# A change to a kernel

A Trainium2 kernel in raw Bass. Each change is traced through the code before it is run; then its result is given, and at the end why.

## The inputs

From the reference program:

~~~python
kernel_name = 'mk_sandwich_d1_jaxref_r4_17c95f'
~~~

The reference program's inputs, by name, type and shape:

~~~text
L0_attn_hidden_states: float32 [2, 2048, 256]
L0_attn_Wq: float32 [256, 256]
L0_attn_bq: float32 [256]
L0_attn_Wk: float32 [256, 256]
L0_attn_bk: float32 [256]
L0_attn_Wv: float32 [256, 256]
L0_attn_bv: float32 [256]
L0_attn_Wo: float32 [768, 256]
L0_attn_bo: float32 [256]
L0_attn_Wg: float32 [256, 3]
L0_attn_bg: float32 [3]
L0_attn_Wc: float32 [1024, 256]
L0_attn_bc: float32 [256]
L0_attn_Ws: float32 [256, 1]
L0_attn_bs: float32 [1]
L0_ffn_wqkv: float32 [2, 256, 1536]
L0_ffn_q_scale: float32 [2, 64]
L0_ffn_k_scale: float32 [2, 64]
L0_ffn_wo: float32 [2, 512, 256]
L0_ffn_ln_g: float32 [2, 256]
L0_ffn_ln_b: float32 [2, 256]
L0_ffn_w1: float32 [2, 256, 1364]
L0_ffn_b1: float32 [2, 1364]
L0_ffn_w2: float32 [2, 682, 256]
L0_ffn_b2: float32 [2, 256]
~~~

## The kernel

This version passes the check below. Parts that the changes do not touch are left out, as marked.

~~~python
from contextlib import ExitStack
import numpy as np
import concourse.bass as bass
from concourse import mybir
ALU = mybir.AluOpType
ACT = mybir.ActivationFunctionType
F32 = mybir.dt.float32
F32R = mybir.dt.float32r
AX_X = mybir.AxisListType.X
P = 128
B, N, D = 2, 2048, 256
DC = D // P
NB = B * N // P
BPB = N // P
GB = 4
NG = NB // GB
GPB = NG // B
GT = GB * P
RATIO, SEL, WIN = 4, 128, 64
NCOMP = N // RATIO
SCALE = 0.25
WK = WIN + WIN // 2
UT = 4 * WIN + WIN // 2
SPREAD = 112
LATE = 2
ROUNDS = SEL // 8
SEGS = 4
NCOM = B * (NCOMP // P)
MADE = 23
BO_GROUPS = (1, 2, 3, 5, 6, 7)
DEPTH, HEADS, DH = 2, 8, 64
INNER = HEADS * DH
QK_SCALE = 8.0
HID = 682
FC = 6
# ... lines 36 to 41 left out
MARK = -3.4e38
# ... lines 43 to 46 left out
def hs_slot(t):
    return t + t // BPB
def build(nc, x0, Wq, bq, Wk, bk, Wv, bv, Wo, bo, Wg, bg, Wc, bc, Ws, bs,
          wqkv, q_scale, k_scale, wo, ln_g, ln_b, w1, b1, w2, b2, rope_base, out):
    with ExitStack() as ctx:
        base = [(nc.sbuf_base + 63) // 64 * 64]
        def place(name, shape, dt=F32):
            size = 4 * int(np.prod(shape[1:]))
            at = base[0]
            base[0] += (size + 31) // 32 * 32
            assert base[0] <= nc.sbuf_top, (name, base[0])
            return nc.alloc_sbuf_tensor_at(name, shape, dt, offset=at)
# ... lines 59 to 64 stand in the diff
        mask_tab = place("mask_tab", [P, 2, P])
        mask_odd = place("mask_odd", [P, 2, P])
        mask_even = place("mask_even", [P, 2, P])
        neg_half = place("neg_half", [P, 16])
        warm = place("warm", [P, 1])
# ... lines 70 to 72 left out
        stage0_base = base[0]
        rope_at = base[0]
        rope = place("rope", [P, BPB, 2, 2, DH])
        wqkv_at = base[0]
# ... lines 77 to 110 left out
        base[0] = rope_at
# ... lines 112 to 115 left out
        base[0] = work_base
# ... lines 117 to 120 left out
        base[0] = wqkv_at
# ... lines 122 to 128 left out
        base[0] = stage0_base
        xnT = place("xnT", [P, DC, B * N])
# ... lines 131 to 133 left out
        wc_sb = place("wc_sb", [P, RATIO * DC, D])
# ... lines 135 to 137 left out
        bqkc_sb = place("bqkc_sb", [P, 3, DC])
        bo_bc = place("bo_bc", [P, D])
        iota1 = place("iota1", [P, P])
        gate = place("gate", [P, NB, 3])
        gsum = place("gsum", [P, NB])
        mask_win = place("mask_win", [P, WK])
        wp_sb = place("wp_sb", [P, 3, DC, D])
        bp_bc = place("bp_bc", [P, 3, D])
        bv_col = place("bv_col", [P, DC])
        after_const = base[0]
        base[0] = max(after_const, work_base)
# ... lines 149 to 165 left out
        base[0] = after_const
# ... lines 167 to 171 left out
        tokT = place("tokT", [P, DC, NCOMP])
        qTc = place("qTc", [P, DC, NCOMP])
        kTc = place("kTc", [P, DC, NCOMP])
        vc = place("vc", [P, NCOMP // P, D])
        pc = place("pc", [P, 2, NCOMP])
        pTc = place("pTc", [P, 2, NCOMP // P, P])
        c_max = place("c_max", [P, NCOM + B, 4])
        co = place("co", [P, NCOM, D])
        tokS = place("tokS", [P, B, DC, P])
        qS = place("qS", [P, B, DC, P])
        kS = place("kS", [P, B, DC, P])
        vS = place("vS", [P, B, D])
        sc_col = place("sc_col", [P, NB])
        sc_row = place("sc_row", [NB, P])
# ... lines 186 to 191 stand in the diff
        count = place("count", [NB, 2, P])
        before_me = place("before_me", [NB, 4])
        rank = place("rank", [NB, 3, P])
# ... lines 195 to 200 stand in the diff
        consts_ready = sem("consts_ready")
        phase_done = sem("phase_done")
        waited = sem("waited")
        HIDDEN = (0, 1, 2, 3, 6, 7, 4, 5)
        EXPED = (0, 1, 2, 3, 6, 4, 7, 5)
# ... lines 206 to 222 left out
        def settle(eng):
            eng.sem_inc(waited, 1)
# ... lines 225 to 234 left out
        w_qk = sem("w_qk")
# ... lines 236 to 247 left out
        x1_made = sem("x1_made")
        x1_stats = sem("x1_stats")
        x1_aggr = sem("x1_aggr")
        x1_step = sem("x1_step")
        x1_root = sem("x1_root")
# ... lines 253 to 258 stand in the diff
        row_made = sem("row_made")
        seg_moved = sem("seg_moved")
        counted = sem("counted")
        ranked = sem("ranked")
        x1_stored = sem("x1_stored")
        hs_moved = sem("hs_moved")
        gate_step = sem("gate_step")
        gate_exp = sem("gate_exp")
# ... lines 267 to 280 left out
        topk_step = sem("topk_step")
        tok_ps = sem("tok_ps")
        tok_ready = sem("tok_ready")
        com_qk_ps = sem("com_qk_ps")
        com_qk = sem("com_qk")
        com_v_ps = sem("com_v_ps")
        com_v = sem("com_v")
        com_s = sem("com_s")
        com_m = sem("com_m")
        com_nm = sem("com_nm")
        com_e = sem("com_e")
        com_f = sem("com_f")
        com_pt_ps = sem("com_pt_ps")
# ... lines 294 to 301 stand in the diff
        bo_added = sem("bo_added")
        raw_attn = sem("raw_attn")
        raw_ffn = sem("raw_ffn")
        split_hi = sem("split_hi")
        wo_loaded = sem("wo_loaded")
        ffn_loaded = sem("ffn_loaded")
        ffn_split = sem("ffn_split")
        sc_made = sem("sc_made")
# ... lines 310 to 384 left out
        def _(sp):
# ... lines 386 to 410 left out
            sp.dma_start(wc_sb[:], Wc.rearrange("(c p) n -> p c n", p=P)).then_inc(w_loaded, 16)
            for g in range(4, NG):
                load_x(g)
            sp.dma_start(wq_sb[:], Wq.rearrange("(c p) n -> p c n", p=P)).then_inc(w_qk, 16)
            sp.dma_start(wk_sb[:], Wk.rearrange("(c p) n -> p c n", p=P)).then_inc(w_qk, 16)
            for i, v in enumerate((bq, bk, bc)):
                sp.dma_start(bqkc_sb[:, i], col(v)).then_inc(w_qk, 16)
            sp.dma_start(bo_bc[:], row_bc(bo)).then_inc(w_qk, 16)
            for started in (v_ready, win_add, x_attn, x_ffn, nT_ps, nT_lo, *out_stored):
                sp.sem_inc(started, 1)
            sp.wait_ge(row_made, 1)
# ... lines 422 to 428 stand in the diff
            end_phase(sp, 1)
            arrive(sp)
            sp.dma_start(wo_sb[:], wo[0].rearrange("(c p) n -> p c n", p=P)).then_inc(wo_loaded, 16)
            for g in range(4):
                sp.dma_start(x0_in[:, g], group_of(x0_b, g)).then_inc(x0_loaded[g], 16)
# ... lines 434 to 438 left out
            def move_group(g):
                sp.wait_ge(x_made, GB * (g + 1))
                shift_down(hs_attn, g * GB + g // GPB, x_sb[:, g * GB:(g + 1) * GB, P:D], GB, hs_moved)
# ... lines 442 to 512 left out
        def _(pool):
# ... lines 514 to 526 left out
            for g in range(NG):
                some = slice(g * GB, (g + 1) * GB)
# ... lines 529 to 538 left out
            pool.affine_select(out=order_tab[:, 0], in_=order_tab[:, 0], compare_op=ALU.is_gt, fill=0.0, base=0,
                               pattern=[[1, NB]], channel_multiplier=-1).then_inc(sc_made, 1)
            pool.affine_select(out=order_tab[:, 1, 0:BPB], in_=order_tab[:, 1, 0:BPB], compare_op=ALU.is_gt, fill=0.0, base=BPB,
                               pattern=[[0, BPB]], channel_multiplier=-1).then_inc(sc_made, 1)
            pool.affine_select(out=order_tab[:, 1, BPB:NB], in_=order_tab[:, 1, BPB:NB], compare_op=ALU.is_ge, fill=0.0, base=-BPB,
                               pattern=[[0, BPB]], channel_multiplier=1).then_inc(sc_made, 1)
            pool.affine_select(out=mask_tab[:, 1], in_=mask_tab[:, 1], compare_op=ALU.is_ge, fill=BIG, base=0,
                               pattern=[[1, P]], channel_multiplier=-1).then_inc(sc_made, 1)
            pool.affine_select(out=mask_even[:, 0], in_=mask_even[:, 0], compare_op=ALU.is_ge, fill=BIG, base=0,
                               pattern=[[-1, P]], channel_multiplier=1).then_inc(sc_made, 1)
            pool.affine_select(out=mask_win[0:WIN], in_=mask_win[0:WIN], compare_op=ALU.is_gt, fill=-BIG, base=WIN,
                               pattern=[[-1, WK]], channel_multiplier=0).then_inc(sc_made, 1)
            pool.wait_ge(sc_made, 16)
            pool.affine_select(out=order_tab[:, 0, BPB:NB], in_=order_tab[:, 0, BPB:NB], compare_op=ALU.is_ge, fill=0.0, base=-BPB,
                               pattern=[[0, BPB]], channel_multiplier=1).then_inc(sc_made, 1)
            pool.affine_select(out=mask_win[WIN:P], in_=mask_win[WIN:P], compare_op=ALU.is_ge, fill=-BIG, base=-WIN // 2,
                               pattern=[[1, WK]], channel_multiplier=0).then_inc(sc_made, 1)
            pool.wait_ge(sc_made, 18)
# ... lines 557 to 566 stand in the diff
            settle(pool)
            for g in BO_GROUPS:
                some = slice(g * GB, (g + 1) * GB)
                pool.tensor_tensor(x_sb[:, some, :], x_sb[:, some, :], bo_bc[:, None, :].broadcast_to([P, GB, D]), ALU.add).then_inc(bo_added, 1)
            await_phase(pool, 1)
            def sum_scales(g):
# ... lines 573 to 577 left out
                pool.tensor_scalar(m_t[:, 0], var, 1.0 + 1e-5, 4e-11, ALU.mult, ALU.add).then_inc(m_step, 1)
# ... lines 579 to 581 left out
                pool.tensor_tensor(m_t[:, 1], m_mv[:, i, :, 0], m_scale[:, i], ALU.mult).then_inc(m_step, 1)
# ... lines 583 to 737 left out
        @block.scalar
        def _(act):
            act.wait_ge(consts_ready, 1)
            act.activation(warm[:], warm[:], ACT.Exp).then_inc(gate_exp, 1)
            def turned_out(g):
# ... lines 743 to 748 stand in the diff
            def qk_out(b):
                for i, (dst, first) in enumerate(((qTc, 4), (kTc, 2 * (1 - b)))):
                    for m in range(DC):
                        act.wait_ge(com_qk_ps, 4 * b + 2 * i + m + 1)
                        act.activation(dst[:, m], bank[:, first + m], ACT.Identity, bias=bqkc_sb[:, i, m:m + 1]).then_inc(com_qk, 1)
            def com_exp(n):
# ... lines 755 to 757 left out
                act.activation(pc[:, n % 2, 0:t_of(n)], bank[:, 4 + n % 2, 0:t_of(n)], ACT.Exp, bias=c_max[:, n, 1:2], scale=SCALE,
                               accum_out=c_max[:, n, 2:3]).then_inc(com_e, 1)
            def com_turned(n):
# ... lines 761 to 763 left out
                act.activation(pTc[:, n % 2, 0:t_of(n) // P], bank[:, 2 + n % 2, 0:t_of(n)].rearrange("p (k q) -> p k q", q=P),
                               ACT.Copy).then_inc(com_pt, 1)
# ... lines 766 to 768 left out
            act.activation(bv_rep[:], bv_col[:, :, None].broadcast_to([P, DC, P]), ACT.Copy).then_inc(wp_ready, 1)
            act.wait_ge(wp_ps, 1)
            act.activation(wvT[:], bank[:, 6].rearrange("p (c m) -> p c m", c=DC), ACT.Copy).then_inc(wp_ready, 1)
            turned_out(2)
            for i in range(3):
                act.wait_ge(wp_ps, 2 + i)
                act.activation(wp_sb[:, i], bank[:, 4 + i].rearrange("p (c n) -> p c n", c=DC), ACT.Copy).then_inc(wp_ready, 1)
            act.wait_ge(wp_ps, 5)
            act.activation(bp_bc[:, 0:2], bank[:, 2].rearrange("p (c n) -> p c n", c=2), ACT.Copy).then_inc(wp_ready, 1)
            act.activation(bp_bc[:, 2], bank[:, 3, 0:D], ACT.Copy).then_inc(wp_ready, 1)
# ... lines 779 to 789 stand in the diff
            com_exp(2)
            com_turned(1)
            com_exp(3)
            tok_out(1, 0)
            com_turned(2)
# ... lines 795 to 815 stand in the diff
                com_turned(NCOM + b)
            end_phase(act, 1)
            def unit_out(k):
                h, u = divmod(k, 4)
# ... lines 820 to 823 left out
                if u < DC:
                    act.activation(qTw[:, h % 2, m, :, 0, :], bank[:, k % 2, 0:4 * WIN].rearrange("p (j t) -> p j t", t=WIN),
                                   ACT.Identity, bias=bqkc_sb[:, 0, m:m + 1])
                    act.activation(qTw[:, h % 2, m, :, 1, :], bank[:, k % 2, WIN // 2:UT].rearrange("p (j t) -> p j t", t=WIN),
                                   ACT.Identity, bias=bqkc_sb[:, 0, m:m + 1]).then_inc(win_qk, 1)
                else:
                    act.activation(kTw[:, h % 2, m], bank[:, k % 2, 0:UT], ACT.Identity, bias=bqkc_sb[:, 1, m:m + 1]).then_inc(win_qk, 1)
# ... lines 831 to 839 left out
            def norm_sum(b):
# ... lines 841 to 844 left out
                act.activation(xs_st[:, r], x_sb[:, b, :], ACT.Identity, bias=m_shift[:, g % 2, r:r + 1],
                               scale=m_scale[:, g % 2, r:r + 1]).then_inc(m_norm, 1)
            def norm_x1(b):
                g, r = divmod(b, GB)
                act.wait_ge(x1_root, g + 1)
                act.activation(x_sb[:, b, :], x0_in[:, g % 4, r], ACT.Identity, bias=f_shift[:, g % 2, r:r + 1],
                               scale=f_r[:, g % 2, r:r + 1]).then_inc(x_made, 1)
# ... lines 852 to 874 left out
            for lay in range(DEPTH):
# ... lines 876 to 1051 left out
                def norm_hi(n, half):
                    for c in range(DC):
                        act.wait_ge(nT_ps, 1 + n + 1)
                        act.activation(h_hi[:, half, c], bank[:, 6 + c], ACT.Identity, bias=ln_gb[:, 1, c:c + 1],
                                       scale=ln_gb[:, 0, c:c + 1]).then_inc(nT_hi, 1)
                def norm_apply(n, g):
# ... lines 1058 to 1060 left out
                    for b in range(GB):
                        t = g * GB + b
                        for c, src in enumerate((x_sb[:, t, 0:P], hs_ffn[:, t + t // BPB, :])):
                            act.activation(hn[:, b, c * P:(c + 1) * P], src, ACT.Identity, bias=n_shift[:, b:b + 1],
                                           scale=rstd[:, b:b + 1]).then_inc(n_norm, 1)
                def last_norm(g, i, load):
# ... lines 1067 to 1070 left out
                    for b in range(GB):
                        act.activation(f_y[:, i, b], x_sb[:, g * GB + b, :], ACT.Identity, bias=l_shift[:, i, b:b + 1],
                                       scale=f_rstd[:, i, b:b + 1]).then_inc(f_norm, 1)
# ... lines 1074 to 1076 left out
                def group(u, i, first, before):
                    g = u * 2 + i
                    k = lay * NG + g
                    for j in range(FC):
# ... lines 1081 to 1095 left out
                        if i == 0 and j == 5 and lay + 1 < DEPTH:
                            act.wait_ge(raw_attn, 16 * (lay + 2))
                            act.activation(wqkv_hi[:, :, bass.ds(u * SHARE, SHARE)], raw[:, 0:2, bass.ds(u * SHARE, SHARE)],
                                           ACT.Copy).then_inc(split_hi, 1)
# ... lines 1100 to 1105 left out
                if not last:
                    act.activation(warm[:], warm[:], ACT.Exp).then_inc(gate_exp, 1)
                    end_phase(act, 4 + 2 * lay)
                else:
                    last_norm(NG - 1, 1, NG // 2)
        @block.tensor
        def _(pe):
            pe.wait_ge(consts_ready, 1)
            def turn(g):
# ... lines 1115 to 1121 stand in the diff
            def marks(g):
                pe.wait_ge(xnT_ready, 2 * (g + 1))
                for t in range(g * GB, (g + 1) * GB):
                    for c in range(DC):
                        mm = pe.matmul(bank[:, 7, 4 * t:4 * t + 4], xnT[:, c, t * P:(t + 1) * P], wsg_sb[:, c], start=(c == 0), stop=(c == DC - 1))
                mm.then_inc(sg_ps, 1)
# ... lines 1128 to 1135 stand in the diff
            def com_qk_of(b, i):
                w_sb, first = ((wq_sb, 4), (wk_sb, 2 * (1 - b)))[i]
                for m in range(DC):
                    for c in range(DC):
                        mm = pe.matmul(bank[:, first + m], w_sb[:, c, m * P:(m + 1) * P], tokT[:, c], start=(c == 0), stop=(c == DC - 1))
                    mm.then_inc(com_qk_ps, 1)
            def com_values(b):
                for kb in range(NCOMP // P):
                    for c in range(DC):
                        mm = pe.matmul(bank[:, 6 + kb // 2, (kb % 2) * D:(kb % 2 + 1) * D], tokT[:, c, kb * P:(kb + 1) * P], wp_sb[:, 0, c],
                                       start=(c == 0), stop=(c == DC - 1))
                mm.then_inc(com_v_ps, 1)
# ... lines 1148 to 1155 stand in the diff
                    pe.wait_ge(com_qk, 4 * (b + 1))
                    qT_of, kT_of = [qTc[:, c, qb * P:(qb + 1) * P] for c in range(DC)], [kTc[:, c] for c in range(DC)]
                if n >= 2:
                    pe.wait_ge(com_e, n - 1)
                for c in range(DC):
                    mm = pe.matmul(bank[:, 4 + n % 2, 0:t_of(n)], qT_of[c], kT_of[c], start=(c == 0), stop=(c == DC - 1))
                mm.then_inc(com_s, 1)
            def com_turn(n):
                pe.wait_ge(com_e, n + 1)
                if n >= 2:
                    pe.wait_ge(com_pt, n - 1)
                for kb in range(t_of(n) // P):
                    tr = pe.transpose(bank[:, 2 + n % 2, kb * P:(kb + 1) * P], pc[:, n % 2, kb * P:(kb + 1) * P], ident[:])
                tr.then_inc(com_pt_ps, 1)
            def com_out(n):
                pe.wait_ge(com_pt, n + 1)
                pe.wait_ge(com_v, n // (NCOMP // P) + 1 if n < NCOM else B + n - NCOM + 1)
                if n >= 2:
                    pe.wait_ge(com_add, n - 1)
                last = t_of(n) // P - 1
                for kb in range(last + 1):
                    v_of = vc[:, kb] if n < NCOM else vS[:, n - NCOM]
                    mm = pe.matmul(bank[:, 6 + n % 2, 0:D], pTc[:, n % 2, kb], v_of, start=(kb == 0), stop=(kb == last))
                mm.then_inc(com_o, 1)
            def select(b):
                pe.wait_ge(sel_made, b + 1)
                for m in range(DC):
                    for c in range(BPB):
                        mm = pe.matmul(bank[:, b, m * P:(m + 1) * P], x_sb[:, b * BPB + c, m * P:(m + 1) * P], sel_m[:, b, c],
                                       start=(c == 0), stop=(c == BPB - 1))
# ... lines 1186 to 1201 stand in the diff
            pe.wait_ge(w_small, 16 * 4)
            marks(0)
            pe.wait_ge(w_prep, 16 * 3)
            for c in range(DC):
                for m in range(DC):
                    tr = pe.transpose(bank[:, 6, (c * DC + m) * P:(c * DC + m + 1) * P], wv_sb[:, m, c * P:(c + 1) * P], ident[:])
            tr.then_inc(wp_ps, 1)
            turn(2)
            marks(1)
            pe.wait_ge(wp_ready, 2)
            for i in range(3):
                for m in range(DC):
                    for c in range(DC):
                        mm = pe.matmul(bank[:, 4 + i, m * D:(m + 1) * D], wvT[:, c, m * P:(m + 1) * P], wo3_sb[:, i * DC + c],
                                       start=(c == 0), stop=(c == DC - 1))
                mm.then_inc(wp_ps, 1)
            for i in range(3):
                for c in range(DC):
                    mm = pe.matmul(bank[:, 2 + i // 2, (i % 2) * D:(i % 2 + 1) * D], bv_rep[:, c], wo3_sb[:, i * DC + c],
                                   start=(c == 0), stop=(c == DC - 1))
            mm.then_inc(wp_ps, 1)
# ... lines 1223 to 1259 stand in the diff
            com_out(2)
            com_turn(3)
            com_out(3)
            pe.wait_ge(tok_ready, 4)
            pe.wait_ge(com_e, 4)
            com_qk_of(1, 0)
            com_qk_of(1, 1)
# ... lines 1267 to 1295 stand in the diff
                com_out(NCOM + b)
            end_phase(pe, 1)
            def token(j):
                return j // BPB * N + j % BPB * WIN
            def unit(k):
                h, u = divmod(k, 4)
                m = u % DC
                w_sb = (wq_sb, wk_sb)[u // DC]
                if k >= 2:
                    pe.wait_ge(win_qk, k - 1)
                for c in range(DC):
                    mm = pe.matmul(bank[:, k % 2, 0:UT], w_sb[:, c, m * P:(m + 1) * P], xnT[:, c, token(4 * h):token(4 * h) + UT],
                                   start=(c == 0), stop=(c == DC - 1))
                mm.then_inc(win_qk_ps, 1)
            def win_values(j):
                if j >= 2:
                    pe.wait_ge(win_v, j - 1)
                for c in range(DC):
                    mm = pe.matmul(bank[0:WK, 2 + j % 2, 0:D], xnT[:, c, token(j):token(j) + WK], wp_sb[:, 2, c], start=(c == 0), stop=(c == DC - 1))
                mm.then_inc(win_v_ps, 1)
            def win_scores(j):
# ... lines 1317 to 1320 left out
                for m in range(DC):
                    mm = pe.matmul(bank[:, 5, 0:WK], qTw[:, i, m, s].rearrange("p a b -> p (a b)"), kTw[:, i, m, s * WIN:s * WIN + WK],
# ... lines 1323 to 1349 left out
            for lay in range(DEPTH):
# ... lines 1351 to 1378 left out
                def project(b, to, done):
# ... lines 1380 to 1409 left out
                    for c in range(DC):
                        pe.matmul(bank[:, to], hT_hi[:, c], wqkv_hi[:, c, cols], start=(c == 0), stop=False)
                        pe.matmul(bank[:, to], hT_hi[:, c], wqkv_lo[:, c, cols], start=False, stop=False)
                        mm = pe.matmul(bank[:, to], hT_lo[:, c], wqkv_hi[:, c, cols], start=False, stop=(c == DC - 1))
# ... lines 1414 to 1434 left out
                def scores(b, part):
# ... lines 1436 to 1475 left out
                    for j in (2 * part, 2 * part + 1):
                        for e in range(2):
                            rows64 = slice(e * DH, (e + 1) * DH)
                            mm = pe.matmul(bank[:, 3 + e, (j % 2) * 2 * P:(j % 2 + 1) * 2 * P], qT[rows64, j],
# ... lines 1480 to 1530 left out
                def values(b, j):
# ... lines 1532 to 1555 left out
                    for c in range(2):
                        for e in range(2):
                            h = 2 * j + e
                            mm = pe.matmul(bank[e * DH:(e + 1) * DH, 7, j * P:(j + 1) * P], v_sb[:, c, h * DH:(h + 1) * DH],
# ... lines 1560 to 1605 left out
                def up(k, j, half, fresh):
# ... lines 1607 to 1613 left out
                    for i, (to, first, n) in enumerate(groups):
# ... lines 1615 to 1617 left out
                        for c in range(DC):
                            pe.matmul(to, w1_hi[:, c, cols], h_hi[:, half, c], start=(c == 0), stop=False)
                            pe.matmul(to, w1_lo[:, c, cols], h_hi[:, half, c], start=False, stop=False)
                            mm = pe.matmul(to, w1_hi[:, c, cols], h_lo[:, half, c], start=False, stop=(c == DC - 1))
                        mm.then_inc((g_ps, a_ps)[i], 1)
                def down(k, j):
# ... lines 1624 to 1627 left out
                    for i in range(GB):
# ... lines 1629 to 1632 left out
                        mm = pe.matmul(to, act_lo[0:w, j % 3, tok], w2_hi[0:w, j], start=False, stop=(j == FC - 1), skip_group_check=True)
# ... lines 1634 to 1662 left out
        def _(dve):
            def x_moments(g):
                dve.wait_ge(x0_loaded[g % 4], 16 * (g // 4 + 1))
                for t in range(g * GB, (g + 1) * GB):
                    dve.bn_stats(l_bst[:, t], x_sb[:, t, :]).then_inc(l_stat_step, 1)
# ... lines 1668 to 1671 left out
            def x_norm(g):
                dve.wait_ge(l_rs, g + 1)
                for t in range(g * GB, (g + 1) * GB):
                    dve.tensor_scalar(x_sb[:, t, :], x_sb[:, t, :], l_mv[:, t, 0:1], l_rstd[:, t:t + 1], ALU.subtract, ALU.mult).then_inc(l_norm, 1)
            def seg_round(r):
                if r == 0:
                    dve.wait_ge(seg_moved, 16)
                else:
                    dve.wait_ge(topk_step, 2 * r)
                dve.max(cand[:, 8 * r:8 * r + 8], seg[:]).then_inc(topk_step, 1)
# ... lines 1682 to 1696 stand in the diff
                    topk.pop(0)()
            def com_values(b):
                dve.wait_ge(com_v_ps, b + 1)
                dve.tensor_tensor(vc[:], bank[:, 6:8].rearrange("p a (k d) -> p (a k) d", d=D),
                                  bp_bc[:, 0][:, None, :].broadcast_to([P, NCOMP // P, D]), ALU.add).then_inc(com_v, 1)
            def com_peak(n):
                dve.wait_ge(com_s, n + 1)
                dve.tensor_reduce(c_max[:, n, 0:1], bank[:, 4 + n % 2, 0:t_of(n)], AX_X, ALU.max).then_inc(com_m, 1)
                dve.wait_ge(com_m, n + 1)
                dve.tensor_scalar(c_max[:, n, 1:2], c_max[:, n, 0:1], -SCALE, None, ALU.mult).then_inc(com_nm, 1)
            def com_weight(n):
                dve.wait_ge(com_e, n + 1)
                dve.reciprocal(c_max[:, n, 3:4], c_max[:, n, 2:3]).then_inc(com_f, 1)
                dve.wait_ge(com_f, 2 * n + 1)
                if n < NCOM:
                    b, qb = divmod(n, NCOMP // P)
                    g_of = gate[:, b * BPB + qb, 0:1]
# ... lines 1714 to 1734 left out
            dve.tensor_tensor(sc_col[:], sg[:, :, 0], bsg_bc[:, 0:1].broadcast_to([P, NB]), ALU.add).then_inc(sg_made, 1)
            dve.tensor_tensor(gate[:], sg[:, :, 1:4], bsg_bc[:, None, 1:4].broadcast_to([P, NB, 3]), ALU.add).then_inc(sg_made, 1)
            dve.wait_ge(row_ps, 1)
            dve.tensor_copy(sc_row[:], bank[0:NB, 0, 0:P]).then_inc(row_made, 1)
            dve.wait_ge(gate_exp, 2)
            dve.tensor_scalar(gate[:], gate[:], 1.0, None, ALU.add).then_inc(gate_step, 1)
            dve.wait_ge(gate_step, 1)
            dve.reciprocal(gate[:], gate[:]).then_inc(gate_step, 1)
            dve.wait_ge(gate_step, 2)
            dve.tensor_reduce(gsum[:], gate[:], AX_X, ALU.add).then_inc(gate_step, 1)
            dve.wait_ge(gate_step, 3)
            dve.tensor_scalar(gsum[:], gsum[:], 1e-6, None, ALU.add).then_inc(gate_step, 1)
            dve.wait_ge(gate_step, 4)
            dve.reciprocal(gsum[:], gsum[:]).then_inc(gate_step, 1)
# ... lines 1749 to 1829 stand in the diff
                com_result(NCOM + b)
            end_phase(dve, 1)
            def win_values(j):
                dve.wait_ge(win_v_ps, j + 1)
                if j >= 2:
                    dve.wait_ge(win_o, j - 1)
                dve.tensor_tensor(vw[0:WK, j % 2], bank[0:WK, 2 + j % 2, 0:D], bp_bc[0:WK, 2, :], ALU.add).then_inc(win_v, 1)
            def win_hide(j):
# ... lines 1838 to 1840 left out
                dve.tensor_tensor_reduce(pw[:, j % 2], bank[:, 5, 0:WK], mask_win[:], -SCALE, 3e38, ALU.add, ALU.min, w_max[:, j % 4, 0:1]).then_inc(win_m, 1)
# ... lines 1842 to 2253 left out
    base = (half + 0.4 * DH).astype(np.float64) / (1.4 * DH)
    scale = base[None, :] ** (((t - N // 2) / 64.0).astype(np.float64))[:, None]
# ... lines 2256 to 2273 left out
~~~

## The check

Each version is built for the chip and then run in the instruction-level simulator with its race detector on. The run must end, and the outputs must be finite and agree with the reference within bounds. A version can fail by a data race, a semaphore race, a deadlock, NaN or inf, wrong values, a read of memory that it has not written, or a refusal by the build. The simulator fills memory that was never written with NaN and refuses most reads of bytes that still belong to an earlier tile.

## Change 1, to the kernel above

~~~diff
--- before.py
+++ after.py
@@ -59,6 +59,7 @@
         def sem(name):
             return ctx.enter_context(nc.semaphore(name))
         x_sb = place("x_sb", [P, NB, D])
+        hs_at = base[0]
         hs_attn = place("hs_attn", [P, NB + B, P])
         hs_ffn = place("hs_ffn", [P, NB + B, P])
         ident = place("ident", [P, P])
@@ -186,6 +187,7 @@
         seg = place("seg", [B * SEGS, N // SEGS])
         cand = place("cand", [B * SEGS, SEL])
         final = place("final", [B, SEGS * SEL])
+        merged = place("merged", [B, SEGS * SEL // 2])
         top8 = place("top8", [B, 8])
         cutoff = place("cutoff", [NB, 1])
         above = place("above", [NB, 2, P])
@@ -195,6 +197,9 @@
         place_row = place("place_row", [NB, P])
         place_col = place("place_col", [P, NB])
         order_tab = place("order_tab", [NB, 2, NB])
+        base[0] = hs_at
+        xr_sb = place("xr_sb", [P, DC, B, RATIO, NCOMP])
+        assert base[0] <= hs_at + 8 * (NB + B) * P
         sel_m = raw[:].rearrange("p a n -> p (a n)")[:, 0:B * BPB * P].rearrange("p (b c n) -> p b c n", b=B, c=BPB)
         bank = ctx.enter_context(nc.psum_tensor("bank", [P, 8, 512], F32))
         x1_dram = nc.dram_tensor("x1_scratch", [NB, P, D], F32, kind="Internal").ap()
@@ -253,6 +258,7 @@
         x_made = sem("x_made")
         xnT_ps = sem("xnT_ps")
         xnT_ready = sem("xnT_ready")
+        xr_ready = sem("xr_ready")
         sg_ps = sem("sg_ps")
         sg_made = sem("sg_made")
         row_ps = sem("row_ps")
@@ -294,8 +300,7 @@
         com_pt = sem("com_pt")
         sel_made = sem("sel_made")
         sel_qk_ps = sem("sel_qk_ps")
-        sel_q = sem("sel_q")
-        sel_k = sem("sel_k")
+        sel_qk = sem("sel_qk")
         com_x = sem("com_x")
         com_o = sem("com_o")
         com_add = sem("com_add")
@@ -422,7 +427,7 @@
             sp.dma_start(seg[:], sc_row[:]).then_inc(seg_moved, 16)
             sp.wait_ge(topk_step, 2 * ROUNDS - 1)
             sp.dma_start(final[:], cand[:]).then_inc(seg_moved, 16)
-            sp.wait_ge(topk_step, 2 * (2 * ROUNDS - 1))
+            sp.wait_ge(topk_step, 2 * (2 * ROUNDS - 1) + 1)
             for b in range(B):
                 sp.dma_start(cutoff[b * BPB:(b + 1) * BPB, :], top8[b:b + 1, 7:8].broadcast_to([1, BPB])).then_inc(seg_moved, 16)
             sp.wait_ge(seg_moved, 64)
@@ -557,10 +562,13 @@
             pool.tensor_copy(mask_odd[:, 0], mask_tab[:, 1]).then_inc(sc_made, 1)
             pool.tensor_copy(mask_odd[:, 1], mask_even[:, 0]).then_inc(sc_made, 1)
             pool.tensor_copy(mask_even[:, 1], mask_tab[:, 1]).then_inc(sc_made, 1)
+            pool.wait_ge(sc_made, MADE - 2)
+            pool.sem_inc(consts_ready, 1)
+            pool.wait_ge(tok_ps, 2 * B)
+            settle(pool)
             pool.memset(hs_attn[:], 0.0).then_inc(sc_made, 1)
             pool.memset(hs_ffn[:], 0.0).then_inc(sc_made, 1)
             pool.wait_ge(sc_made, MADE)
-            pool.sem_inc(consts_ready, 1)
             arrive(pool)
             pool.wait_ge(tok_ps, 4 * B)
             pool.wait_ge(w_qk, 16 * 6)
@@ -743,6 +751,8 @@
                 for c in range(DC):
                     act.wait_ge(xnT_ps, 2 * g + c + 1)
                     act.activation(xnT[:, c, g * GT:(g + 1) * GT], bank[:, c], ACT.Copy).then_inc(xnT_ready, 1)
+                    act.activation(xr_sb[:, c, g // GPB, :, g % GPB * P:(g % GPB + 1) * P],
+                                   bank[:, c].rearrange("p (i r) -> p r i", r=RATIO), ACT.Copy).then_inc(xr_ready, 1)
             def tok_out(b, m):
                 act.wait_ge(tok_ps, 2 * b + m + 1)
                 act.activation(tokT[:, m], bank[:, 2 * (1 - b) + m], ACT.Identity, bias=bqkc_sb[:, 2, m:m + 1]).then_inc(tok_ready, 1)
@@ -779,11 +789,11 @@
             for g in range(3, NG):
                 turned_out(g)
             act.wait_ge(w_qk, 16 * 6)
+            act.wait_ge(sg_made, 2)
+            act.activation(gate[:], gate[:], ACT.Exp, scale=-1.0).then_inc(gate_exp, 1)
             for m in range(DC):
                 tok_out(0, m)
             qk_out(0)
-            act.wait_ge(sg_made, 2)
-            act.activation(gate[:], gate[:], ACT.Exp, scale=-1.0).then_inc(gate_exp, 1)
             com_exp(0)
             com_exp(1)
             com_turned(0)
@@ -795,21 +805,27 @@
             tok_out(1, 1)
             com_turned(3)
             qk_out(1)
+            def sel_out(b):
+                act.wait_ge(tok_ps, 4 + 2 * (b + 1))
+                act.activation(tokS[:, b], bank[:, b, 0:DC * P].rearrange("p (c n) -> p c n", c=DC), ACT.Copy).then_inc(tok_ready, 1)
+            def sel_qk_out(b):
+                act.wait_ge(sel_qk_ps, b + 1)
+                for i, dst in enumerate((qS, kS)):
+                    for m in range(DC):
+                        act.activation(dst[:, b, m], bank[:, b, (DC * i + m) * P:(DC * i + m + 1) * P], ACT.Identity,
+                                       bias=bqkc_sb[:, i, m:m + 1]).then_inc(sel_qk, 1)
             com_exp(4)
             com_exp(5)
+            sel_out(0)
             com_turned(4)
             com_exp(6)
+            sel_out(1)
             com_turned(5)
             com_exp(7)
+            sel_qk_out(0)
             com_turned(6)
+            sel_qk_out(1)
             com_turned(7)
-            for b in range(B):
-                act.wait_ge(tok_ps, 4 + 2 * (b + 1))
-                act.activation(tokS[:, b], bank[:, b, 0:DC * P].rearrange("p (c n) -> p c n", c=DC), ACT.Copy).then_inc(tok_ready, 1)
-            for b in range(B):
-                act.wait_ge(sel_qk_ps, b + 1)
-                for m in range(DC):
-                    act.activation(qS[:, b, m], bank[:, 2 + b, m * P:(m + 1) * P], ACT.Identity, bias=bqkc_sb[:, 0, m:m + 1]).then_inc(sel_q, 1)
             for b in range(B):
                 com_exp(NCOM + b)
             for b in range(B):
@@ -1115,7 +1131,7 @@
                 pe.wait_ge(l_norm, (g + 1) * GB)
                 for c in range(DC):
                     if g:
-                        pe.wait_ge(xnT_ready, 2 * (g - 1) + c + 1)
+                        pe.wait_ge(xr_ready, 2 * (g - 1) + c + 1)
                     for i in range(GB):
                         tr = pe.transpose(bank[:, c, i * P:(i + 1) * P], x_sb[:, g * GB + i, c * P:(c + 1) * P], ident[:])
                     tr.then_inc(xnT_ps, 1)
@@ -1128,8 +1144,7 @@
             def compress(b, n):
                 m, r = divmod(n, RATIO * DC)
                 r, c = divmod(r, DC)
-                xr = xnT[:, c, b * N:(b + 1) * N].rearrange("p (i r) -> p r i", r=RATIO)[:, r]
-                mm = pe.matmul(bank[:, 2 * (1 - b) + m], wc_sb[:, r * DC + c, m * P:(m + 1) * P], xr,
+                mm = pe.matmul(bank[:, 2 * (1 - b) + m], wc_sb[:, r * DC + c, m * P:(m + 1) * P], xr_sb[:, c, b, r],
                                start=(r == 0 and c == 0), stop=(r == RATIO - 1 and c == DC - 1))
                 if r == RATIO - 1 and c == DC - 1:
                     mm.then_inc(tok_ps, 1)
@@ -1148,8 +1163,7 @@
             def com_scores(n):
                 if n >= NCOM:
                     b = n - NCOM
-                    pe.wait_ge(sel_q, 2 * (b + 1))
-                    pe.wait_ge(sel_k, 2 * (b + 1))
+                    pe.wait_ge(sel_qk, 4 * (b + 1))
                     qT_of, kT_of = [qS[:, b, c] for c in range(DC)], [kS[:, b, c] for c in range(DC)]
                 else:
                     b, qb = divmod(n, NCOMP // P)
@@ -1186,16 +1200,16 @@
                     mm.then_inc(tok_ps, 1)
             def sel_project(b):
                 pe.wait_ge(tok_ready, 2 * B + b + 1)
-                pe.wait_ge(com_pt, NCOM)
-                pe.wait_ge(com_e, NCOM)
                 for i, w_sb in enumerate((wq_sb, wk_sb)):
                     for m in range(DC):
                         for c in range(DC):
-                            mm = pe.matmul(bank[:, 2 + 2 * i + b, m * P:(m + 1) * P], w_sb[:, c, m * P:(m + 1) * P], tokS[:, b, c],
+                            mm = pe.matmul(bank[:, b, (DC * i + m) * P:(DC * i + m + 1) * P], w_sb[:, c, m * P:(m + 1) * P], tokS[:, b, c],
                                            start=(c == 0), stop=(c == DC - 1))
                 mm.then_inc(sel_qk_ps, 1)
+            def sel_values(b):
+                pe.wait_ge(sel_qk, 4 * (b + 1))
                 for c in range(DC):
-                    mm = pe.matmul(bank[:, b, DC * P:DC * P + D], tokS[:, b, c], wp_sb[:, 1, c], start=(c == 0), stop=(c == DC - 1))
+                    mm = pe.matmul(bank[:, b, 0:D], tokS[:, b, c], wp_sb[:, 1, c], start=(c == 0), stop=(c == DC - 1))
                 mm.then_inc(com_v_ps, 1)
             turn(0)
             turn(1)
@@ -1223,37 +1237,43 @@
             turn(3)
             marks(2)
             marks(3)
+            turn(4)
+            turn(5)
+            marks(4)
+            turn(6)
+            marks(5)
+            turn(7)
+            marks(6)
+            marks(7)
             pe.wait_ge(w_loaded, 16)
             pe.wait_ge(wp_ready, 7)
-            for n in range(2 * RATIO * DC):
-                compress(0, n)
-                if n % GB == GB - 1:
-                    turn(4 + n // GB)
-                    if n >= GB:
-                        marks(3 + n // GB)
-            marks(NG - 1)
-            pe.wait_ge(tok_ready, 2)
-            pe.wait_ge(w_qk, 16 * 6)
-            com_qk_of(0, 0)
-            pe.wait_ge(sg_made, 2)
-            pe.transpose(bank[0:NB, 0, 0:P], sc_col[:], ident[:]).then_inc(row_ps, 1)
-            com_qk_of(0, 1)
-            com_values(0)
-            pe.wait_ge(row_made, 1)
             filler = [lambda n=n: compress(1, n) for n in range(2 * RATIO * DC)]
             def fill(n):
                 for _ in range(n):
                     filler.pop(0)()
+            for n in range(2 * RATIO * DC):
+                compress(0, n)
+                if n == 3:
+                    pe.wait_ge(sg_made, 2)
+                    pe.wait_ge(xr_ready, 2 * NG)
+                    pe.transpose(bank[0:NB, 0, 0:P], sc_col[:], ident[:]).then_inc(row_ps, 1)
+            pe.wait_ge(row_made, 1)
+            fill(2)
+            pe.wait_ge(tok_ready, 2)
+            pe.wait_ge(w_qk, 16 * 6)
+            com_qk_of(0, 0)
+            com_qk_of(0, 1)
+            com_values(0)
             com_scores(0)
             com_scores(1)
             fill(4)
             com_turn(0)
             com_scores(2)
-            fill(4)
+            fill(3)
             com_out(0)
             com_turn(1)
             com_scores(3)
-            fill(4)
+            fill(3)
             com_out(1)
             com_turn(2)
             fill(4)
@@ -1267,29 +1287,31 @@
             pe.wait_ge(com_add, 4)
             com_values(1)
             com_scores(4)
-            com_scores(5)
-            com_turn(4)
-            com_scores(6)
-            com_out(4)
-            com_turn(5)
-            com_scores(7)
-            com_out(5)
-            com_turn(6)
             pe.wait_ge(consts_ready, 2)
             pe.wait_ge(counted, 4)
             pe.matmul(bank[0:NB, 0, 0:2], order_tab[:, 0], count[:, :, P - 1], start=True, stop=True)
             pe.matmul(bank[0:NB, 0, 2:3], order_tab[:, 1], count[:, 0, P - 1:P], start=True, stop=True).then_inc(row_ps, 1)
+            com_scores(5)
+            com_turn(4)
+            com_scores(6)
+            pe.wait_ge(ranked, 8)
+            pe.transpose(bank[:, 1, 0:NB], place_row[:], ident[0:NB, 0:NB]).then_inc(row_ps, 1)
+            com_out(4)
+            com_turn(5)
+            select(0)
+            com_scores(7)
+            com_out(5)
+            select(1)
+            com_turn(6)
+            sel_project(0)
             com_out(6)
             com_turn(7)
-            pe.wait_ge(ranked, 8)
-            pe.transpose(bank[:, 1, 0:NB], place_row[:], ident[0:NB, 0:NB]).then_inc(row_ps, 1)
+            sel_project(1)
             com_out(7)
-            for b in range(B):
-                select(b)
-            for b in range(B):
-                sel_project(b)
-            for b in range(B):
-                com_scores(NCOM + b)
+            sel_values(0)
+            com_scores(NCOM)
+            sel_values(1)
+            com_scores(NCOM + 1)
             for b in range(B):
                 com_turn(NCOM + b)
             for b in range(B):
@@ -1682,15 +1704,16 @@
                 if r < ROUNDS - 1:
                     dve.wait_ge(topk_step, 2 * r + 1)
                     dve.match_replace(seg[:], cand[:, 8 * r:8 * r + 8], seg[:], MARK).then_inc(topk_step, 1)
+            def merge():
+                dve.wait_ge(seg_moved, 32)
+                lists = final[:].rearrange("b (s two n) -> b s two n", two=2, n=SEL)
+                dve.tensor_tensor(merged[:].rearrange("b (s n) -> b s n", n=SEL), lists[:, :, 0, :], lists[:, :, 1, ::-1], ALU.max).then_inc(topk_step, 1)
             def final_round(r):
-                if r == 0:
-                    dve.wait_ge(seg_moved, 32)
-                else:
-                    dve.wait_ge(topk_step, 2 * ROUNDS - 1 + 2 * r)
-                dve.max(top8[:], final[:]).then_inc(topk_step, 1)
+                dve.wait_ge(topk_step, 2 * ROUNDS + 2 * r)
+                dve.max(top8[:], merged[:]).then_inc(topk_step, 1)
                 if r < ROUNDS - 1:
-                    dve.wait_ge(topk_step, 2 * ROUNDS - 1 + 2 * r + 1)
-                    dve.match_replace(final[:], top8[:], final[:], MARK).then_inc(topk_step, 1)
+                    dve.wait_ge(topk_step, 2 * ROUNDS + 2 * r + 1)
+                    dve.match_replace(merged[:], top8[:], merged[:], MARK).then_inc(topk_step, 1)
             topk = [lambda r=r: seg_round(r) for r in range(ROUNDS)] + [lambda r=r: final_round(r) for r in range(ROUNDS)]
             def rounds(n):
                 for _ in range(n):
@@ -1749,81 +1772,90 @@
             dve.wait_ge(gate_step, 5)
             dve.tensor_tensor(gate[:], gate[:], gsum[:, :, None].broadcast_to([P, NB, 3]), ALU.mult).then_inc(gate_step, 1)
             dve.wait_ge(gate_step, 6)
+            def places():
+                dve.wait_ge(seg_moved, 64)
+                dve.tensor_scalar(above[:, 0], sc_row[:], cutoff[:], None, ALU.is_gt).then_inc(counted, 1)
+                dve.tensor_scalar(above[:, 1], sc_row[:], cutoff[:], None, ALU.is_equal).then_inc(counted, 1)
+                for i in range(2):
+                    dve.wait_ge(counted, 2 + i)
+                    dve.tensor_tensor_scan(count[:, i], above[:, i], above[:, i], 0.0, ALU.add, ALU.max).then_inc(counted, 1)
+            def ranks():
+                dve.wait_ge(row_ps, 2)
+                dve.tensor_copy(before_me[:, 0:3], bank[0:NB, 0, 0:3]).then_inc(ranked, 1)
+                dve.wait_ge(ranked, 1)
+                dve.tensor_scalar(before_me[:, 3:4], before_me[:, 2:3], -1.0, float(SEL), ALU.mult, ALU.add).then_inc(ranked, 1)
+                dve.wait_ge(ranked, 2)
+                dve.wait_ge(counted, 4)
+                dve.tensor_scalar(rank[:, 0], count[:, 1], before_me[:, 1:2], before_me[:, 3:4], ALU.add, ALU.min).then_inc(ranked, 1)
+                dve.tensor_scalar(rank[:, 1], count[:, 1], before_me[:, 1:2], before_me[:, 3:4], ALU.add, ALU.is_le).then_inc(ranked, 1)
+                dve.wait_ge(ranked, 4)
+                dve.scalar_tensor_tensor(rank[:, 2], count[:, 0], before_me[:, 0:1], rank[:, 0], ALU.add, ALU.add).then_inc(ranked, 1)
+                dve.tensor_tensor(rank[:, 1], rank[:, 1], above[:, 1], ALU.mult).then_inc(ranked, 1)
+                dve.wait_ge(ranked, 6)
+                dve.tensor_tensor(rank[:, 1], rank[:, 1], above[:, 0], ALU.add).then_inc(ranked, 1)
+                dve.wait_ge(ranked, 7)
+                dve.tensor_tensor(place_row[:], rank[:, 1], rank[:, 2], ALU.mult).then_inc(ranked, 1)
+            def columns():
+                dve.wait_ge(row_ps, 3)
+                dve.tensor_copy(place_col[:], bank[:, 1, 0:NB]).then_inc(ranked, 1)
+                dve.wait_ge(ranked, 9)
+                dve.wait_ge(consts_ready, 2)
+            def choose(b):
+                dve.tensor_tensor(sel_m[:, b], iota1[:, None, :].broadcast_to([P, BPB, P]),
+                                  place_col[:, b * BPB:(b + 1) * BPB, None].broadcast_to([P, BPB, P]), ALU.is_equal).then_inc(sel_made, 1)
+            def sel_values(b):
+                dve.wait_ge(com_v_ps, B + b + 1)
+                dve.tensor_tensor(vS[:, b], bank[:, b, 0:D], bp_bc[:, 1], ALU.add).then_inc(com_v, 1)
+            def add_com(b):
+                some = slice(b * BPB, b * BPB + NCOMP // P)
+                dve.tensor_tensor(x_sb[:, some, :], x_sb[:, some, :], co[:, b * (NCOMP // P):(b + 1) * (NCOMP // P)], ALU.add).then_inc(com_x, 1)
+            rounds(ROUNDS - 1)
             com_values(0)
             com_peak(0)
             com_peak(1)
-            rounds(5)
+            rounds(1)
             com_weight(0)
             com_peak(2)
+            merge()
             rounds(4)
             com_result(0)
             com_weight(1)
             com_peak(3)
-            rounds(4)
+            rounds(6)
             com_result(1)
             com_weight(2)
-            rounds(3)
+            rounds(4)
             com_result(2)
             com_weight(3)
             com_result(3)
-            rounds(8)
+            rounds(2)
+            places()
             com_values(1)
             com_peak(4)
+            ranks()
             com_peak(5)
-            rounds(1)
             com_weight(4)
+            columns()
+            choose(0)
             com_peak(6)
-            rounds(2)
             com_result(4)
             com_weight(5)
+            choose(1)
             com_peak(7)
-            rounds(5)
             com_result(5)
             com_weight(6)
-            dve.wait_ge(seg_moved, 64)
-            dve.tensor_scalar(above[:, 0], sc_row[:], cutoff[:], None, ALU.is_gt).then_inc(counted, 1)
-            dve.tensor_scalar(above[:, 1], sc_row[:], cutoff[:], None, ALU.is_equal).then_inc(counted, 1)
-            for i in range(2):
-                dve.wait_ge(counted, 2 + i)
-                dve.tensor_tensor_scan(count[:, i], above[:, i], above[:, i], 0.0, ALU.add, ALU.max).then_inc(counted, 1)
-            dve.wait_ge(row_ps, 2)
-            dve.tensor_copy(before_me[:, 0:3], bank[0:NB, 0, 0:3]).then_inc(ranked, 1)
-            dve.wait_ge(ranked, 1)
-            dve.tensor_scalar(before_me[:, 3:4], before_me[:, 2:3], -1.0, float(SEL), ALU.mult, ALU.add).then_inc(ranked, 1)
-            dve.wait_ge(ranked, 2)
-            dve.wait_ge(counted, 4)
-            dve.tensor_scalar(rank[:, 0], count[:, 1], before_me[:, 1:2], before_me[:, 3:4], ALU.add, ALU.min).then_inc(ranked, 1)
-            dve.tensor_scalar(rank[:, 1], count[:, 1], before_me[:, 1:2], before_me[:, 3:4], ALU.add, ALU.is_le).then_inc(ranked, 1)
-            dve.wait_ge(ranked, 4)
-            dve.scalar_tensor_tensor(rank[:, 2], count[:, 0], before_me[:, 0:1], rank[:, 0], ALU.add, ALU.add).then_inc(ranked, 1)
-            dve.tensor_tensor(rank[:, 1], rank[:, 1], above[:, 1], ALU.mult).then_inc(ranked, 1)
-            dve.wait_ge(ranked, 6)
-            dve.tensor_tensor(rank[:, 1], rank[:, 1], above[:, 0], ALU.add).then_inc(ranked, 1)
-            dve.wait_ge(ranked, 7)
-            dve.tensor_tensor(place_row[:], rank[:, 1], rank[:, 2], ALU.mult).then_inc(ranked, 1)
             com_result(6)
             com_weight(7)
-            dve.wait_ge(row_ps, 3)
-            dve.tensor_copy(place_col[:], bank[:, 1, 0:NB]).then_inc(ranked, 1)
-            dve.wait_ge(ranked, 9)
-            dve.wait_ge(consts_ready, 2)
-            for b in range(B):
-                dve.tensor_tensor(sel_m[:, b], iota1[:, None, :].broadcast_to([P, BPB, P]),
-                                  place_col[:, b * BPB:(b + 1) * BPB, None].broadcast_to([P, BPB, P]), ALU.is_equal).then_inc(sel_made, 1)
+            dve.wait_ge(tok_ps, 4 * B)
+            dve.wait_ge(com_add, NCOM - 1)
+            add_com(0)
             com_result(7)
-            for b in range(B):
-                dve.wait_ge(sel_qk_ps, b + 1)
-                for m in range(DC):
-                    dve.tensor_scalar(kS[:, b, m], bank[:, 4 + b, m * P:(m + 1) * P], bqkc_sb[:, 1, m:m + 1], None, ALU.add).then_inc(sel_k, 1)
-                dve.wait_ge(com_v_ps, B + b + 1)
-                dve.tensor_tensor(vS[:, b], bank[:, b, DC * P:DC * P + D], bp_bc[:, 1], ALU.add).then_inc(com_v, 1)
-            for b in range(B):
-                com_peak(NCOM + b)
-            dve.wait_ge(tok_ps, 4 * B)
+            sel_values(0)
+            com_peak(NCOM)
+            sel_values(1)
+            com_peak(NCOM + 1)
             dve.wait_ge(com_add, NCOM)
-            for b in range(B):
-                some = slice(b * BPB, b * BPB + NCOMP // P)
-                dve.tensor_tensor(x_sb[:, some, :], x_sb[:, some, :], co[:, b * (NCOMP // P):(b + 1) * (NCOMP // P)], ALU.add).then_inc(com_x, 1)
+            add_com(1)
             for b in range(B):
                 com_weight(NCOM + b)
             for b in range(B):
~~~

### Trace

1. The hunks in diff order.
- SBUF: `hs_at` marks the start of `hs_attn`/`hs_ffn`. `merged` [2, 256] is new, and `xr_sb` [P,2,2,4,512] is laid over the hs pair.
- Semaphores: `xr_ready` is new, and `sel_q`/`sel_k` become `sel_qk`.
- SP: the last top-k wait goes from 62 to 63.
- Pool: `consts_ready` is raised at `MADE - 2`, and the hs memsets wait for `tok_ps` 4.
- ACT `turned_out`: a second copy from `bank[:, c]` to `xr_sb`.
- ACT: the gate Exp moves earlier, and `sel_out`/`sel_qk_out` are placed among `com_exp`/`com_turned`.
- PE: `turn` waits on `xr_ready`, `compress` reads `xr_sb`, and `sel_project` uses banks 0/1. `sel_values` is new, and the phase order is rewritten.
- DVE: `merge` is added, `final_round` works on `merged`, and the code is reordered into `places`, `ranks`, `columns`, `choose`, `sel_values` and `add_com`.

2. Overlay size. With NB = 32 and B = 2, each hs buffer is 34*128*4 = 17408 B, 34816 B together. `xr_sb` is 2*2*4*512*4 = 32768 B. The assert bound is 8*34*128 = 34816, so it holds.

3. Are the hs memsets ordered after the last read of `xr_sb`? `compress` increments `tok_ps` once per (b, m), so 4 is reached by the last matmul of `compress(1, 15)`. Pool has `pool.wait_ge(tok_ps, 2 * B)`, which is 4, so the overwrite follows every read. The memsets raise `sc_made` to 23, and `arrive(pool)` follows `wait_ge(sc_made, MADE)`. The count before them is 16 + 2 + 3 = 21 = `MADE - 2`, so `consts_ready` 2 does not depend on `tok_ps`. No cycle forms here.

4. Is `xr_sb` written before `compress` reads it? `turn(7)` waits for `xr_ready` up to 2*6+1+1 = 14, which covers groups 0 to 6, and `compress(0, n)` needs groups 0 to 3. `compress(1, n)` comes after `pe.wait_ge(xr_ready, 2 * NG)`. The operand shapes agree: the destination slice is [P,4,128], and 512 tokens arranged as "p r i" are [P,4,128]. Bank 0 is free for the row transpose after that same wait, and bank 0 is refilled only after `row_made` 1. Closed.

5. Top-k counts. The segment rounds give 16 + 15 = 31, and `merge` makes 32. Final round 0 waits 32, its max makes 33, `match_replace` waits 33 and makes 34. Round 15 waits 62 and its max makes 63, equal to SP's `2 * (2 * ROUNDS - 1) + 1`. DVE calls: 15+1 segment rounds, `merge`, then 4+6+4+2 = 16 final rounds. Each 128-list is descending, so max(a[i], b[127-i]) keeps exactly the top 128 of two lists, and the 128th value of `merged` is the right cutoff. The Trainium skill allows a step of -1 in an access pattern; whether the slice `::-1` builds is not shown. The arithmetic is sound.

6. PE filler: 2 + 4 + 3 + 3 + 4 (kept) = 16, the length of the list. Batch 0 of the compressed branch:
- `com_qk_of(0, ·)` writes banks 4, 5, 2, 3 after `tok_ready` 2.
- `com_scores(0)` waits for `com_qk` 4.
- `com_turn(0)` writes bank 2 after ACT has read it.

On ACT the gate Exp waits for `sg_made` 2, fed by `marks(7)`, which is issued before `compress`. No cycle there.

7. Batch 1 up to the ranks. PE issues `com_values(1)`, `com_scores(4)`, then waits for `consts_ready` 2 and `counted` 4. DVE reaches `places()` after `com_result(3)` and all rounds; SP supplies `seg_moved` 64. `counted` 4 is met. The rank matmuls go to bank 0, whose kT contents ACT has read by `com_qk` 8. `ranks()` gets `row_ps` 2 and raises `ranked` to 8. All of this can proceed.

8. Does the new ACT order match the new PE order for batch 1? ACT runs:
`com_exp(4)`, `com_exp(5)`, `sel_out(0)`, `com_turned(4)`, `com_exp(6)`, `sel_out(1)`, `com_turned(5)`.
`sel_out(0)` begins with `act.wait_ge(tok_ps, 4 + 2 * (b + 1))`, a wait for 6.
PE runs:
`com_scores(5)`, `com_turn(4)`, `com_scores(6)`, `ranked` wait, transpose, `com_out(4)`, `com_turn(5)`, `select(0)`.
`tok_ps` stands at 4 after the sixteen fills, and the increments to 5 and 6 come from `select(0)`.
Before that, `com_out(4)` executes `pe.wait_ge(com_pt, n + 1)`, a wait for 5. `com_turned(0..3)` give `com_pt` 4, and the fifth increment belongs to `com_turned(4)`, placed on ACT behind `sel_out(0)`.

9. Could anything break that loop? Another increment of `tok_ps` would be needed, but the counts are exact: `compress` gives 4, `select` gives 2 per batch, and the DVE and Pool waits for `4 * B` = 8 match that total. `com_pt` has one increment per `com_turned`; `com_turn(n)`'s wait for n-1 and `com_out(n)`'s for n+1 agree with that. PE and ACT each pass their own waits in program order, so neither call can be skipped. The Trainium skill's "Debugging Trainium Hangs" names an unsatisfiable set of semaphore waits as a usual cause of a hang. The cycle is ACT at `tok_ps` >= 6, needing PE `select(0)`; PE at `com_pt` >= 5, needing ACT `com_turned(4)`.

10. DVE at that moment: it can finish `com_weight(4)`, `columns()`, `choose(0)` and `com_peak(6)`, since `com_s` 7 comes from `com_scores(6)`. It then stops in `com_result(4)`, which needs the output of `com_out(4)`. It offers neither missing increment. Pool waits for `tok_ps` 8.

11. Remaining places. `sel_project(b)` writes 512 columns of bank b after `tok_ready` 5 + b, which follows `sel_out(b)`'s read. `sel_values(b)` overwrites the bank after `sel_qk` 4(b+1), when ACT has read it. `sel_m` lies in `raw`, whose placement is left out, so its earlier write cannot be judged. `add_com(0)` changes `x_sb` after `tok_ps` 8, when both selects are done. None of these is reached before the stall apart from `choose(0)`.

12. Weighing. The ACT/PE cycle of steps 8 and 9 holds on every schedule, as it rests only on program order and exact counts. The reversed slice and the unseen placement of `raw` are only possible sources of an earlier failure. The expected outcome is a hang in the compressed branch of batch 1, at `sel_out(0)` against `com_out(4)`.

Verdict before the run: it deadlocks (chance of passing: 3 in 100).

### Result

The version deadlocked.

~~~text
DeadlockException: Deadlock detected!
simulate(): machine quiescent with 6 timeline(s) still parked — deadlock:
  Core 0: PE waits for ACT, ACT waits for PE.
  The program has branches, so an instruction said to be still to come may never run.
  Core 0: PE is stuck at I-5017 (EventSemaphore, just before kernel.py:1192): com_pt (Sem168) is 4 and must be >= 5. ACT I-2082 (Activation, kernel.py:774) would add 1, but comes 2 instructions after I-2079, where ACT is stuck; 5 more instructions would add to it.
  Core 0: ACT is stuck at I-2079 (Activation, kernel.py:810): tok_ps (Sem156) is 4 and must be >= 6. PE I-5044 (Matmult, kernel.py:1198) would add 1, but comes 25 instructions after I-5017, where PE is stuck; 3 more instructions would add to it.
  Core 0: DVE is stuck at I-10070 (EventSemaphore, just before kernel.py:1744): com_o (Sem173) is 4 and must be >= 5. PE I-5021 (Matmult, kernel.py:1192) would add 1, but comes 4 instructions after I-5017, where PE is stuck; 5 more instructions would add to it.
  Core 0: SP is stuck at I-228 (EventSemaphore, just before kernel.py:436): phase_done (Sem101) is 2 and must be >= 5. PL I-976 (Drain, just before kernel.py:621) would add 1, but comes 96 instructions after I-809, where PL is stuck; 22 more instructions would add to it.
  Core 0: PL is stuck at I-809 (EventSemaphore, just before kernel.py:578): tok_ps (Sem156) is 4 and must be >= 8. PE I-5044 (Matmult, kernel.py:1198) would add 1, but comes 25 instructions after I-5017, where PE is stuck; 3 more instructions would add to it.
~~~

## Trying a fix

Step 8 found it: ACT I-2079 holds `tok_ps` 4 of 6 while PE I-5017 holds `com_pt` 4 of 5. Likewise, `sel_out(1)` needs `tok_ps` 8 from `select(1)`, behind `com_out(5)`, which needs `com_turned(5)`. Each turn must precede its selection copy.

~~~diff
--- before.py
+++ after.py
@@ -817,9 +817,9 @@
             com_exp(4)
             com_exp(5)
+            com_turned(4)
             sel_out(0)
-            com_turned(4)
             com_exp(6)
+            com_turned(5)
             sel_out(1)
-            com_turned(5)
             com_exp(7)
             sel_qk_out(0)
~~~

`com_turned(4)` frees `com_out(4)`, so `select(0)` brings `tok_ps` to 6; `com_turned(5)` does the same for `com_out(5)` and `select(1)`, which brings it to 8. `sel_project(0)` and `sel_project(1)` already precede `com_out(6)` and `com_out(7)`, so the two `sel_qk_out` calls may stay. No count changes. The later code has not run yet: `sel_m` inside `raw`, and the left-out waits, could still hide a race, but the printed orders agree. Chance of passing: 79 in 100.

The patched version passed the check.

The run confirms that the two swaps clear the stall and that the rest of the program, `sel_m` in `raw` included, passes the check; the patched version was not run on a chip. They cure the fault and keep the interleaving, giving up only the two early places of `sel_out`. Issuing `select(0)` before `com_out(4)` and `select(1)` between `com_out(4)` and `com_out(5)` on PE would also fit the printed waits. Neither swap was tested alone.

## Why change 1 failed

An engine passes its waits in program order, so a wait must not stand ahead of an instruction that its own producer needs, directly or through another engine. The rule comes from the code's waits. A chip would hang too: the Trainium skill's "Debugging Trainium Hangs" lists an unsatisfiable set of semaphore waits as a cause. Before the change, ACT took `tokS` out after `com_turned(7)`, and PE ran `select` after `com_out(7)`.

The trace in hindsight. Steps 8 and 9 decided it, and step 10 also named where DVE stops. The recount holds: 16 fills, `topk_step` 63, `sc_made` 21, `tok_ps` total 8. The trace stopped at the first cycle and did not list the second, `sel_out(1)` against `com_out(5)`, which no run showed alone. The first run already indicates that the `::-1` slice builds, since the program ran to the stall. The placement of `raw`, left out, stayed open in step 11; the patched version keeps those lines and passes in the simulator. The orderings claimed in steps 3, 4, 6 and 11 raised no fault in that run.

To carry over. When work of a later stage is interleaved into two engines' in-order streams, pair each moved wait with its producer and check that nothing ahead of that producer needs an increment placed behind the wait; repeat it for every later trip.
